# A change to a kernel

A Trainium2 kernel in Tile for eight cores. Each change is traced through the code before it is run; then its result is given, and at the end why.

## The inputs

From the reference program:

~~~python
kernel_name = 'mk_adaln_d1_jaxref_r4_e3b618'
_drawn_inputs = setup_float32
def setup_float32(seed: int=0):
    np.random.seed(seed)
    _w = jnp.asarray
    def _L0_attn_setup():
        import jax, jax.numpy as jnp
        import numpy as np
        import math
        HIDDEN = 256
        key = jax.random.key(0)
        kx, kq, kk, kv = jax.random.split(key, 4)
        B, S, H = (4, 1024, HIDDEN)
        scale = 1.0 / math.sqrt(H)
        x = jax.random.normal(kx, (B, S, H), dtype=jnp.float32)
        Wq = jax.random.normal(kq, (H, H), dtype=jnp.float32) * scale
        Wk = jax.random.normal(kk, (H, H), dtype=jnp.float32) * scale
        Wv = jax.random.normal(kv, (H, H), dtype=jnp.float32) * scale
        return {'x': x, 'Wq': Wq, 'Wk': Wk, 'Wv': Wv}
    _L0_attn_in = _L0_attn_setup()
    def _L0_ffn_setup():
        import jax, jax.numpy as jnp
        import numpy as np
        from jax import lax
        D = 256
        E = 8
        F = 1024
        TOP_K = 2
        key = jax.random.key(0)
        ks = jax.random.split(key, 8)
        s = 0.02
        return {'x': jax.random.normal(ks[0], (4, 512, D), dtype=jnp.float32), 'gate_w': jax.random.normal(ks[1], (D, E), dtype=jnp.float32) * s, 'gate_b': jnp.zeros((E,), dtype=jnp.float32), 'w1': jax.random.normal(ks[2], (E, D, F), dtype=jnp.float32) * s, 'b1': jnp.zeros((E, F), dtype=jnp.float32), 'w2': jax.random.normal(ks[3], (E, F, D), dtype=jnp.float32) * s, 'b2': jnp.zeros((E, D), dtype=jnp.float32)}
    _L0_ffn_in = _L0_ffn_setup()
    _L0_c = _w((lambda *s: np.random.randn(*s).astype(np.float32) * 0.05)(8, 256))
    _L0_wmod = _w((lambda *s: np.random.randn(*s).astype(np.float32) * 0.05)(256, 6 * 256) * 256 ** (-0.5))
    _d = {'L0_attn_x': _L0_attn_in['x'], 'L0_attn_Wq': _L0_attn_in['Wq'], 'L0_attn_Wk': _L0_attn_in['Wk'], 'L0_attn_Wv': _L0_attn_in['Wv'], 'L0_ffn_gate_w': _L0_ffn_in['gate_w'], 'L0_ffn_gate_b': _L0_ffn_in['gate_b'], 'L0_ffn_w1': _L0_ffn_in['w1'], 'L0_ffn_b1': _L0_ffn_in['b1'], 'L0_ffn_w2': _L0_ffn_in['w2'], 'L0_ffn_b2': _L0_ffn_in['b2'], 'L0_c': _L0_c, 'L0_wmod': _L0_wmod}
    _x0 = _d['L0_attn_x']
    _d['L0_attn_x'] = jax.random.normal(jax.random.fold_in(jax.random.key(0), 1), (8, 512, 256), dtype=_x0.dtype)
    del _x0
    return _d
def setup_float32(seed=0):
    import zlib
    import numpy as np
    out = dict(_drawn_inputs(seed))
    spreads = {'L0_ffn_gate_b': (0.0, 0.49), 'L0_ffn_b1': (0.0, 0.8), 'L0_ffn_b2': (0.0, 0.45)}
    factors = {'L0_ffn_w1': 2.913, 'L0_ffn_w2': 2.717}
    for name, (base, spread) in spreads.items():
        noise = np.random.default_rng([zlib.crc32(name.encode()), seed]).standard_normal(out[name].shape)
        drawn = base * np.exp(spread * noise) if base else spread * noise
        out[name] = jnp.asarray(drawn.astype(out[name].dtype))
    for name, factor in factors.items():
        out[name] = (out[name] * factor).astype(out[name].dtype)
    return out
def setup_inputs():
    return {k: jnp.asarray(v).astype(jnp.bfloat16) for k, v in setup_float32(0).items()}
~~~

## The kernel

This version passes the check below.

~~~python
import numpy as np
import ml_dtypes
import concourse.bass as bass
import concourse.tile as tile
from concourse import mybir
from concourse.libnrt import PhysicalAddress, get_dma_mask_from_physical, logical_to_physical_core_id
F32 = mybir.dt.float32
BF = mybir.dt.bfloat16
F16 = mybir.dt.float16
I32 = mybir.dt.int32
U32 = mybir.dt.uint32
ALU = mybir.AluOpType
AF = mybir.ActivationFunctionType
AX = mybir.AxisListType
ET = mybir.EngineType
PSUM = bass.MemoryType.PSUM
T, D, E, FF = 512, 256, 8, 1024
NC4 = 4
def input_shard_spec():
    ax = ("core_a", "core_b", "hbm")
    return {"L0_attn_x": (ax, None, None), "L0_c": (ax, None)}
def _consts():
    p = np.arange(128)
    ident = np.eye(128, dtype=np.float32)
    upper = (p[:, None] < p[None, :]).astype(np.float32)
    ones = np.ones((128, 128), np.float32)
    mask = np.where(p[None, :] <= p[:, None], 0.0, 1e30).astype(np.float32)
    tok = np.stack([np.repeat(p[:, None].astype(np.float32), 1, 1)[:, 0]] * 4 +
                   [np.full(128, c * 128.0, np.float32) for c in range(4)], 1)
    return np.concatenate([ident, upper, ones, mask, tok], 1).astype(ml_dtypes.bfloat16)
def kernel(tc, ins, outs):
    nc = tc.nc
    out = outs[0]
    V, A, G, PE, SP = nc.vector, nc.scalar, nc.gpsimd, nc.tensor, nc.sync
    cst_d = nc.inline_tensor(_consts(), name="cst_tab")
    from contextlib import ExitStack
    with ExitStack() as st:
        cp = st.enter_context(tc.tile_pool(name="cp", bufs=1))
        wk = st.enter_context(tc.tile_pool(name="wk", bufs=2))
        pb = st.enter_context(tc.tile_pool(name="pb", bufs=3, space=PSUM))
        pd = st.enter_context(tc.tile_pool(name="pd", bufs=1, space=PSUM))
        pt = st.enter_context(tc.tile_pool(name="pt", bufs=2, space=PSUM))
        pa = st.enter_context(tc.tile_pool(name="pa", bufs=2, space=PSUM))
        st.enter_context(tc.manual_schedule(engines={ET.PE, ET.Activation, ET.DVE}))
        def big(name="big", dt=F32, shape=None):
            return pb.tile(shape or [128, 512], dt, name=name, tag="big")
        def trp(name="tr", dt=BF, shape=None):
            return pt.tile(shape or [128, 512], dt, name=name, tag="tr")
        def acc(name="acc", dt=F32, shape=None):
            return pa.tile(shape or [128, 512], dt, name=name, tag="acc")
        cst = cp.tile([128, 520], BF, name="cst")
        x_sb = cp.tile([128, NC4, D], BF, name="x_sb")
        crow = cp.tile([1, 256], BF, name="crow")
        bsm = cp.tile([80, 128], BF, name="bsm")
        wq = cp.tile([128, 2, 256], BF, name="wq")
        wkk = cp.tile([128, 2, 256], BF, name="wkk")
        wv = cp.tile([128, 2, 256], BF, name="wv")
        wmodA = cp.tile([128, 2, 512], BF, name="wmodA")
        wmodB = cp.tile([128, 2, 1024], BF, name="wmodB")
        gw = cp.tile([128, 2, E], BF, name="gw")
        gb8 = cp.tile([128, E], BF, name="gb8")
        w1 = [cp.tile([128, 2, FF], BF, name=f"w1_{e}") for e in range(E)]
        w2 = [cp.tile([128, 8, D], BF, name=f"w2_{e}") for e in range(E)]
        wm = ins["L0_wmod"].rearrange("(k p) n -> p k n", p=128)
        A.dma_start(out=crow[:], in_=ins["L0_c"][0:1, :])
        xin = ins["L0_attn_x"][0].rearrange("(c p) d -> p c d", p=128)
        SP.dma_start(out=x_sb[:, 0:2, :], in_=xin[:, 0:2, :])
        SP.dma_start(out=x_sb[:, 2:4, :], in_=xin[:, 2:4, :])
        A.dma_start(out=wmodA[:], in_=wm[:, :, 0:512])
        SP.dma_start(out=wq[:], in_=ins["L0_attn_Wq"].rearrange("(k p) n -> p k n", p=128))
        SP.dma_start(out=wkk[:], in_=ins["L0_attn_Wk"].rearrange("(k p) n -> p k n", p=128))
        SP.dma_start(out=cst[:], in_=cst_d[:, :])
        SP.dma_start(out=wmodB[:, :, 0:768], in_=wm[:, :, 512:1280])
        SP.dma_start(out=gw[:], in_=ins["L0_ffn_gate_w"].rearrange("(k p) n -> p k n", p=128))
        SP.dma_start(out=wv[:], in_=ins["L0_attn_Wv"].rearrange("(k p) n -> p k n", p=128))
        SP.dma_start(out=gb8[:], in_=ins["L0_ffn_gate_b"][:].partition_broadcast(128))
        SP.dma_start(out=bsm[0:64, :], in_=ins["L0_ffn_b1"].rearrange("e (f p) -> (e f) p", p=128))
        SP.dma_start(out=bsm[64:80, :], in_=ins["L0_ffn_b2"].rearrange("e (m p) -> (e m) p", p=128))
        xT = cp.tile([128, 2, 512], BF, name="xT")
        for k in range(2):
            SP.dma_start_transpose(out=xT[:, k, :], in_=ins["L0_attn_x"][0][:, k * 128:k * 128 + 128])
        SP.dma_start(out=wmodB[:, :, 768:1024], in_=wm[:, :, 1280:1536])
        for e in range(E):
            SP.dma_start(out=w1[e][:], in_=ins["L0_ffn_w1"][e].rearrange("(k p) n -> p k n", p=128))
            SP.dma_start(out=w2[e][:], in_=ins["L0_ffn_w2"][e].rearrange("(f p) n -> p f n", p=128))
        ident = cst[:, 0:128]
        upper = cst[:, 128:256]
        ones = cst[:, 256:384]
        cmask = cst[:, 384:512]
        tokid = cst[:, 512:520]
        wz = cp.tile([128, 512], BF, name="wz")
        V.memset(wz[:], 0.0)
        one1 = cp.tile([1, 1], BF, name="one1")
        V.memset(one1[:], 1.0)
        epsc = cp.tile([128, 1], F32, name="epsc")
        V.memset(epsc[:], 1e-5)
        A.preload_act_table_set("natural_log_exp_and_others")
        def warm(n, cols=512):
            dm = pd.tile([128, 512], F32, name="dm", tag="dm")
            for _ in range(n):
                PE.matmul(dm[:, 0:cols], lhsT=wz[:, 0:128], rhs=wz[:, 0:cols], start=True, stop=True)
        iota = cp.tile([128, 1024], F16, name="iota")
        G.iota(iota[:], pattern=[[1, 1024]], base=0, channel_multiplier=0, allow_small_or_imprecise_dtypes=True)
        iocol = cp.tile([128, 8], F32, name="iocol")
        G.iota(iocol[:], pattern=[[128, 8]], base=0, channel_multiplier=1, allow_small_or_imprecise_dtypes=True)
        io8 = cp.tile([128, 8], F32, name="io8")
        G.iota(io8[:], pattern=[[1, 8]], base=0, channel_multiplier=0, allow_small_or_imprecise_dtypes=True)
        negone = cp.tile([128, 4], F32, name="negone")
        G.memset(negone[:], -1.0)
        euler = cp.tile([128, 4], F32, name="euler")
        G.memset(euler[:], float(np.e))
        regs_t = cp.tile([1, 25], I32, name="regs_t")
        G.memset(regs_t[:, 16:17], 1)
        clampc = cp.tile([1, 16], F32, name="clampc")
        G.memset(clampc[:, 0:8], 1.0)
        G.memset(clampc[:, 8:16], 0.0)
        v_sb = cp.tile([128, 4, 256], BF, name="v_sb")
        xgT = cp.tile([128, 2, 1536], BF, name="xgT")
        yT = cp.tile([128, 2, 1536], BF, name="yT")
        ye = [cp.tile([128, 2, 512], BF, name=f"ye{i}") for i in range(2)]
        rt = cp.tile([128, 5, 10], BF, name="rt")
        every = cp.tile([128, 4, 8, 256], BF, name="every")
        mine = cp.tile([128, 4, 256], BF, name="mine")
        warm(5)
        scp = acc("scp", shape=[128, 2])
        for k in range(2):
            PE.matmul(scp[:, k:k + 1], lhsT=crow[:, k * 128:k * 128 + 128], rhs=one1[:], start=True, stop=True)
        warm(4)
        mv = cp.tile([128, 4, 2], F32, name="mv")
        bst = cp.tile([128, 4, 6], F32, name="bst")
        rs1 = cp.tile([128, 4], F32, name="rs1")
        cc_ = cp.tile([128, 2], F32, name="cc_")
        ex = cp.tile([128, 2], F32, name="ex")
        sl = cp.tile([128, 2], F32, name="sl")
        s3 = cp.tile([128, 2, 2], BF, name="s3")
        xh = cp.tile([128, 4, 256], BF, name="xh")
        m_sb = cp.tile([128, 2, 256], BF, name="m_sb")
        def ln_rstd(dst, src):
            A.activation(dst, src, AF.Ln, bias=epsc[:])
            A.activation(dst, dst, AF.Exp, scale=-0.5)
        A.activation(ex[:], scp[:], AF.Exp, scale=-1.0)
        A.copy(cc_[:], scp[:])
        V.bn_stats(bst[:, 0, :], x_sb[:, 0, :])
        V.bn_stats(bst[:, 1, :], x_sb[:, 1, :])
        V.bn_aggr(mv[:, 0, :], bst[:, 0, :])
        V.tensor_scalar(ex[:], ex[:], 1.0, None, ALU.add)
        V.bn_aggr(mv[:, 1, :], bst[:, 1, :])
        V.reciprocal(ex[:], ex[:])
        ln_rstd(rs1[:, 0:2], mv[:, 0:2, 1])
        V.bn_stats(bst[:, 2, :], x_sb[:, 2, :])
        with tc.manual_schedule(engines={ET.Pool}):
            G.tensor_tensor(sl[:], cc_[:], ex[:], ALU.mult)
            G.tensor_tensor(s3[:, 0, :], cc_[:], ex[:], ALU.mult)
            G.tensor_tensor(s3[:, 1, :], sl[:], s3[:, 0, :], ALU.subtract)
            G.memset(xgT[:, :, 1024:1536], 0.0)
            G.memset(ye[0][:], 0.0)
        V.bn_stats(bst[:, 3, :], x_sb[:, 3, :])
        V.bn_aggr(mv[:, 2, :], bst[:, 2, :])
        V.bn_aggr(mv[:, 3, :], bst[:, 3, :])
        ln_rstd(rs1[:, 2:4], mv[:, 2:4, 1])
        mps = acc("mps", shape=[128, 12, 2])
        modc = cp.tile([128, 12], F32, name="modc")
        sa_ = [modc[:, m:m + 1] for m in range(2)]
        ca1 = [modc[:, 2 + m:3 + m] for m in range(2)]
        sb_ = [modc[:, 6 + m:7 + m] for m in range(2)]
        cb1 = [modc[:, 8 + m:9 + m] for m in range(2)]
        def modmm(lo, hi, wt, b0):
            for j in range(lo, hi):
                for k in range(2):
                    PE.matmul(mps[:, j, :], lhsT=wt[:, k, (j - b0) * 128:(j - b0) * 128 + 128],
                              rhs=s3[:, :, k], start=(k == 0), stop=(k == 1))
        def xhat1(c):
            V.tensor_scalar(xh[:, c, :], x_sb[:, c, :], mv[:, c, 0:1], rs1[:, c:c + 1], ALU.subtract, ALU.mult)
        halves = (slice(0, 256), slice(256, 512))
        hT = cp.tile([128, 2, 512], BF, name="hT")
        gT = cp.tile([128, 2, 512], BF, name="gT")
        def hpt(hf):
            hq = [(trp if hf == 0 else (big, acc)[k])("hq", dt=BF, shape=[128, 256]) for k in range(2)]
            for i in range(2):
                for k in range(2):
                    PE.transpose(hq[k][:, i * 128:i * 128 + 128], xh[:, hf * 2 + i, k * 128:k * 128 + 128], ident)
            return hq
        modmm(0, 4, wmodA, 0)
        mp = [big("mp", shape=[128, 256]) for m in range(2)]
        for m in range(2):
            for k in range(2):
                PE.matmul(mp[m][:], lhsT=wq[:, k, m * 128:m * 128 + 128], rhs=wkk[:, k, :], start=(k == 0), stop=(k == 1))
        xhat1(0)
        V.tensor_reduce(modc[:, 0:4], mps[:, 0:4, :], AX.X, ALU.add)
        xhat1(1)
        V.tensor_scalar(modc[:, 2:4], modc[:, 2:4], 1.0, None, ALU.add)
        h0 = hpt(0)
        xhat1(2)
        xhat1(3)
        A.activation(m_sb[:, 0, :], mp[0][:], AF.Copy, scale=-1.0 / 16)
        V.tensor_scalar(m_sb[:, 1, :], mp[1][:], -1.0 / 16, None, ALU.mult)
        A.activation(hT[:, 1, halves[0]], h0[1][:], AF.Identity, scale=ca1[1], bias=sa_[1])
        V.tensor_scalar(hT[:, 0, halves[0]], h0[0][:], ca1[0], sa_[0], ALU.mult, ALU.add)
        h1 = hpt(1)
        V.tensor_scalar(hT[:, 0, halves[1]], h1[0][:], ca1[0], sa_[0], ALU.mult, ALU.add)
        A.activation(hT[:, 1, halves[1]], h1[1][:], AF.Identity, scale=ca1[1], bias=sa_[1])
        def gproj(hf):
            gp = [(trp if hf == 0 else big)("gp", dt=F32, shape=[128, 256]) for m in range(2)]
            for m in range(2):
                for k in range(2):
                    PE.matmul(gp[m][:], lhsT=m_sb[:, k, m * 128:m * 128 + 128], rhs=hT[:, k, halves[hf]],
                              start=(k == 0), stop=(k == 1))
            return gp
        gsg = cp.tile([128, 2, 2], F32, name="gsg")
        gab = cp.tile([128, 2, 2], F32, name="gab")
        def clamp1(i):
            src = modc[:, 4 + 6 * i:6 + 6 * i]
            V.scalar_tensor_tensor(gab[:, i, :], src, -1.0, src, ALU.mult, ALU.max)
            V.tensor_scalar(gsg[:, i, :], src, 0.0, 0.5, ALU.is_ge, ALU.subtract)
        def clamp2(i):
            V.tensor_scalar(gab[:, i, :], gab[:, i, :], 0.25, 2.0, ALU.max, ALU.mult)
        def clamp3(i):
            V.tensor_tensor(gcl[:, i, :], gab[:, i, :], gsg[:, i, :], ALU.mult)
        gcl = cp.tile([128, 2, 2], F32, name="gcl")
        gb_ = [gcl[:, 1, m:m + 1] for m in range(2)]
        gsp = cp.tile([128, 2, 4, E], BF, name="gsp")
        gf = cp.tile([128, 2, 2, E], F32, name="gf")
        csum = cp.tile([128, 4, E], F32, name="csum")
        csm = cp.tile([128, 2, E], F32, name="csm")
        cgate = cp.tile([128, E], F32, name="cgate")
        gmn = cp.tile([128, E], F32, name="gmn")
        gc_ = cp.tile([128, 2, E], F32, name="gc_")
        ghl = cp.tile([128, 2, 2, E], BF, name="ghl")
        gag = cp.tile([128, 2, E], BF, name="gag")
        dga = cp.tile([128, 2, 128], BF, name="dga")
        wvT = cp.tile([128, 2, 264], BF, name="wvT")
        vg_sb = cp.tile([128, 4, 8], BF, name="vg_sb")
        nms = cp.tile([128, 4], F32, name="nms")
        rl = cp.tile([128, 4], F32, name="rl")
        ri = cp.tile([128, 4], F32, name="ri")
        spA, prs, pts, pps, ops, vps = {}, {}, {}, {}, {}, {}
        modmm(4, 10, wmodB, 4)
        g0 = gproj(0)
        V.tensor_reduce(modc[:, 4:10], mps[:, 4:10, :], AX.X, ALU.add)
        A.copy(gT[:, 0, halves[0]], g0[0][:])
        A.copy(gT[:, 1, halves[0]], g0[1][:])
        pool_order = st.enter_context(ExitStack())
        pool_order.enter_context(tc.manual_schedule(engines={ET.Pool}))
        V.tensor_scalar(modc[:, 8:10], modc[:, 8:10], 1.0, None, ALU.add)
        clamp1(0)
        V.tensor_tensor(gf[:], gw[:].unsqueeze(2).to_broadcast([128, 2, 2, E]),
                        modc[:, 6:10].rearrange("p (v k) -> p k v", v=2).unsqueeze(3).to_broadcast([128, 2, 2, E]), ALU.mult)
        clamp2(0)
        G.tensor_copy(gsp[:, :, 0:2, :], gf[:])
        G.tensor_tensor(gsp[:, :, 2:4, :], gf[:], gsp[:, :, 0:2, :], ALU.subtract)
        g1 = gproj(1)
        clamp3(0)
        A.copy(gT[:, 0, halves[1]], g1[0][:])
        for k in range(2):
            V.tensor_scalar(dga[:, k, :], ident, gcl[:, 0, k:k + 1], None, ALU.mult)
        A.copy(gT[:, 1, halves[1]], g1[1][:])
        def score(cs):
            sp = big("sp")
            o = 0
            for c in cs:
                n = (c + 1) * 128
                s_ = spA[c] = sp[:, o:o + n]
                o += n
                PE.matmul(s_, lhsT=gT[:, 0, c * 128:n], rhs=hT[:, 0, 0:n], start=True, stop=False)
                PE.matmul(s_[:, c * 128:n], lhsT=ident, rhs=cmask, start=False, stop=False, skip_group_check=True)
                PE.matmul(s_, lhsT=gT[:, 1, c * 128:n], rhs=hT[:, 1, 0:n], start=False, stop=True)
        def rmin(c):
            V.tensor_reduce(nms[:, c:c + 1], spA[c], AX.X, ALU.min)
        def pexp(c):
            pr = prs[c] = wk.tile([128, 512], BF, name="pr", bufs=4)
            A.activation(pr[:, 0:(c + 1) * 128], spA[c], AF.Exp, bias=nms[:, c:c + 1], scale=-1.0, accum_out=rl[:, c:c + 1])
        def pri(c):
            V.reciprocal(ri[:, c:c + 1], rl[:, c:c + 1])
        def pnorm(c):
            pn = wk.tile([128, 512], BF, name="pn", tag="pn", bufs=4)
            n = (c + 1) * 128
            V.tensor_scalar(pn[:, 0:n], prs[c][:, 0:n], ri[:, c:c + 1], None, ALU.mult)
            prs[c] = pn
        def ptm(c):
            pp = pps[c] = trp("pp")
            for b in range(c + 1):
                PE.transpose(pp[:, b * 128:b * 128 + 128], prs[c][:, b * 128:b * 128 + 128], ident)
        def ptc(c, eng=None):
            pT = pts[c] = wk.tile([128, 512], BF, name="pT", bufs=4)
            (eng or V.tensor_copy)(pT[:, 0:(c + 1) * 128], pps[c][:, 0:(c + 1) * 128])
        def vmm(p):
            vp = acc("vp")
            for c in (2 * p, 2 * p + 1):
                for k in range(2):
                    PE.matmul(vp[:, (c % 2) * 256:(c % 2) * 256 + 256], lhsT=hT[:, k, c * 128:c * 128 + 128], rhs=wvT[:, k, 0:256],
                              start=(k == 0), stop=(k == 1))
            vps[p] = vp
        def vcp(p):
            A.copy(v_sb[:, 2 * p:2 * p + 2, :], vps[p][:])
        x2 = cp.tile([128, 4, 256], F32, name="x2")
        xh2 = cp.tile([128, 4, 256], BF, name="xh2")
        mv2 = cp.tile([128, 4, 2], F32, name="mv2")
        rs2 = cp.tile([128, 4], F32, name="rs2")
        nmr = cp.tile([128, 4], F32, name="nmr")
        lg = cp.tile([128, 4, 8], F32, name="lg")
        m8 = cp.tile([128, 4, 8], F32, name="m8")
        i8 = cp.tile([128, 4, 8], U32, name="i8")
        b2s = cp.tile([128, 4, 6], F32, name="b2s")
        def pv(c, bank):
            op = ops[c] = bank("op", dt=F32, shape=[128, 264])
            PE.matmul(op[:, 0:256], lhsT=ident, rhs=x_sb[:, c, :], start=True, stop=False)
            for b in range(c + 1):
                PE.matmul(op[:, 0:256], lhsT=pts[c][:, b * 128:b * 128 + 128], rhs=v_sb[:, b, :], start=False, stop=(b == c))
        def pvg(c):
            op = ops[c]
            cs = slice(c * 128, c * 128 + 128)
            for k in range(2):
                for h in range(2):
                    PE.matmul(op[:, 256:264], lhsT=xT[:, k, cs], rhs=ghl[:, k, h, :], start=(k + h == 0), stop=False)
            for b in range(c + 1):
                PE.matmul(op[:, 256:264], lhsT=pts[c][:, b * 128:b * 128 + 128], rhs=vg_sb[:, b, :], start=False, stop=(b == c))
        def q_bn(c):
            V.bn_stats(b2s[:, c, :], ops[c][:, 0:256])
        def q_ag(c):
            V.bn_aggr(mv2[:, c, :], b2s[:, c, :])
            ln_rstd(rs2[:, c:c + 1], mv2[:, c, 1:2])
            if c == 2:
                G.tensor_scalar(nmr[:, c:c + 1], mv2[:, c, 0:1], rs2[:, c:c + 1], -1.0, ALU.mult, ALU.mult)
        def q_lg(c):
            V.scalar_tensor_tensor(lg[:, c, :], ops[c][:, 256:264], rs2[:, c:c + 1], cgate[:], ALU.mult, ALU.add)
        def q_mx(c):
            V.max(m8[:, c, :], lg[:, c, :])
        def q_ix(c):
            V.max_index(i8[:, c, :], m8[:, c, :], lg[:, c, :])
        def q_x2(c):
            A.copy(x2[:, c, :], ops[c][:, 0:256])
            if c != 2:
                G.tensor_scalar(xh2[:, c, :], x2[:, c, :], mv2[:, c, 0:1], rs2[:, c:c + 1], ALU.subtract, ALU.mult)
        def xhat(c):
            A.activation(xh2[:, c, :], x2[:, c, :], AF.Identity, scale=rs2[:, c:c + 1], bias=nmr[:, c:c + 1])
        score((0, 1))
        cps = acc("cps", shape=[128, 4, E])
        for k in range(2):
            PE.matmul(cps[:], lhsT=ones, rhs=gsp[:, k], start=(k == 0), stop=(k == 1))
        A.copy(csum[:], cps[:])
        G.tensor_tensor(csm[:], csum[:, 0:2, :], csum[:, 2:4, :], ALU.add)
        G.tensor_scalar(gmn[:], csm[:, 1, :], -1.0 / 256, None, ALU.mult)
        G.tensor_tensor(gc_[:], gf[:, :, 1, :], gmn[:].unsqueeze(1).to_broadcast([128, 2, E]), ALU.add)
        G.tensor_copy(ghl[:, :, 0, :], gc_[:])
        G.tensor_tensor(gag[:], gc_[:], gcl[:, 0, :].unsqueeze(2).to_broadcast([128, 2, E]), ALU.mult)
        G.tensor_tensor(ghl[:, :, 1, :], gc_[:], ghl[:, :, 0, :], ALU.subtract)
        G.tensor_tensor(cgate[:], csm[:, 0, :], gb8[:], ALU.add)
        rmin(0)
        wvp = [trp("wvp", dt=F32, shape=[128, 256]) for h in range(2)]
        for o in range(2):
            for h in range(2):
                PE.matmul(wvp[h][:, o * 128:o * 128 + 128], lhsT=wv[:, o, h * 128:h * 128 + 128], rhs=dga[:, o, :],
                          start=True, stop=True)
        score((3,))
        rmin(1)
        A.copy(wvT[:, 1, 0:256], wvp[1][:])
        pexp(0)
        pexp(1)
        V.tensor_copy(wvT[:, 0, 0:256], wvp[0][:])
        score((2,))
        rmin(3)
        pri(0)
        vmm(0)
        vmm(1)
        pexp(3)
        pnorm(0)
        pri(1)
        ptm(0)
        rmin(2)
        vcp(0)
        pexp(2)
        pnorm(1)
        up = big("up", shape=[128, 2, 8])
        for h in range(2):
            for o in range(2):
                PE.matmul(up[:, h, :], lhsT=wv[:, o, h * 128:h * 128 + 128], rhs=gag[:, o, :], start=(o == 0), stop=(o == 1))
        V.tensor_copy(wvT[:, :, 256:264], up[:])
        ptm(1)
        vcp(1)
        pri(3)
        ptc(0)
        vg = big("vg", shape=[128, 4, 8])
        for c in range(4):
            for k in range(2):
                PE.matmul(vg[:, c, :], lhsT=hT[:, k, c * 128:c * 128 + 128], rhs=wvT[:, k, 256:264], start=(k == 0), stop=(k == 1))
        pnorm(3)
        ptc(1)
        pv(0, big)
        ptm(3)
        V.tensor_copy(vg_sb[:], vg[:])
        pri(2)
        pv(1, big)
        pvg(0)
        pnorm(2)
        ptc(3)
        ptm(2)
        pvg(1)
        q_bn(0)
        ptc(2)
        pv(3, acc)
        pvg(3)
        q_ag(0)
        q_bn(1)
        pv(2, acc)
        pvg(2)
        q_ag(1)
        q_lg(0)
        q_x2(0)
        warm(4)
        q_bn(3)
        q_mx(0)
        q_lg(1)
        q_ag(3)
        q_ix(0)
        q_bn(2)
        q_mx(1)
        q_ag(2)
        A.preload_act_table_set("gelu_and_others")
        q_x2(1)
        q_ix(1)
        q_lg(3)
        q_mx(3)
        q_lg(2)
        q_ix(3)
        q_mx(2)
        q_x2(3)
        q_x2(2)
        xhat(2)
        q_ix(2)
        mps2 = trp("mps2", dt=F32, shape=[128, 2, 2])
        for j in range(2):
            for k in range(2):
                PE.matmul(mps2[:, j, :], lhsT=wmodB[:, k, 768 + j * 128:896 + j * 128], rhs=s3[:, :, k], start=(k == 0), stop=(k == 1))
        bps = trp("bps")
        PE.transpose(bps[:, 0:80], bsm[:], ident[0:80, 0:80])
        warm(4)
        bT = cp.tile([128, 80], F32, name="bT")
        f12b = i8[:, :, 0:2].rearrange("p c a -> p a c").unsqueeze(3).to_broadcast([128, 2, 4, 8])
        io8b = io8[:].unsqueeze(1).unsqueeze(1).to_broadcast([128, 2, 4, 8])
        oh = cp.tile([128, 2, 4, 8], BF, name="oh")
        gtm = cp.tile([128, 2, 4, 8], BF, name="gtm")
        mg = cp.tile([128, 2, 4, 8], BF, name="mg")
        V.tensor_tensor(oh[:], io8b, f12b, ALU.is_equal)
        V.tensor_tensor(mg[:, 0], oh[:, 0], oh[:, 1], ALU.add)
        V.tensor_tensor(gtm[:], io8b, f12b, ALU.is_gt)
        V.tensor_tensor(mg[:, 1], gtm[:, 0], gtm[:, 1], ALU.add)
        posp = big("posp", shape=[128, 4, 8])
        PE.matmul(posp[:], lhsT=upper, rhs=mg[:, 0], start=True, stop=False)
        for b in range(3):
            PE.matmul(posp[:, b + 1:4, :], lhsT=ones, rhs=mg[:, 0, b, :].unsqueeze(1).to_broadcast([128, 3 - b, 8]),
                      start=False, stop=False, skip_group_check=True)
        for b in range(4):
            PE.matmul(posp[:], lhsT=ones, rhs=mg[:, 1, b, :].unsqueeze(1).to_broadcast([128, 4, 8]),
                      start=False, stop=(b == 3))
        totp = big("totp", shape=[128, 2, 8])
        for b in range(4):
            PE.matmul(totp[:], lhsT=ones, rhs=mg[:, :, b, :], start=(b == 0), stop=(b == 3))
        warm(4)
        pq = cp.tile([128, 2, 4, 8], F32, name="pq")
        V.tensor_tensor(pq[:], oh[:], posp[:].unsqueeze(1).to_broadcast([128, 2, 4, 8]), ALU.mult)
        p12 = cp.tile([128, 2, 4], F32, name="p12")
        V.tensor_reduce(p12[:], pq[:], AX.X, ALU.add)
        cum = cp.tile([128, 9], F32, name="cum")
        nsum = cp.tile([128, 4], F32, name="nsum")
        V.scalar_tensor_tensor(nsum[:], p12[:, 0, :], -1.0, p12[:, 1, :], ALU.mult, ALU.subtract)
        dif = cp.tile([128, 4], F32, name="dif")
        dab = cp.tile([128, 4], F32, name="dab")
        pm = cp.tile([128, 5, 1024], BF, name="pm")
        dv = cp.tile([128, 4], F32, name="dv")
        ev = cp.tile([128, 4], F32, name="ev")
        G.tensor_tensor(dv[:], m8[:, :, 1], m8[:, :, 0], ALU.subtract)
        G.tensor_tensor(ev[:], euler[:], dv[:], ALU.pow)
        wa = cp.tile([128, 2, 4], F32, name="wa")
        wo = cp.tile([128, 2, 4, 8], F32, name="wo")
        G.tensor_scalar(dv[:], ev[:], 1.0, None, ALU.add)
        G.tensor_tensor(wa[:, 0, :], dv[:], negone[:], ALU.pow)
        G.tensor_tensor(wa[:, 1, :], ev[:], wa[:, 0, :], ALU.mult)
        G.tensor_tensor(wo[:], oh[:], wa[:].unsqueeze(3).to_broadcast([128, 2, 4, 8]), ALU.mult)
        G.tensor_tensor(rt[:, 0:4, 0:8], wo[:, 0], wo[:, 1], ALU.add)
        G.tensor_copy(rt[:, 0:4, 8], tokid[:, 0:4])
        G.tensor_copy(rt[:, 0:4, 9], tokid[:, 4:8])
        G.tensor_copy(rt[:, 4, :], rt[:, 0, :])
        G.memset(cum[:, 8:9], 1024.0)
        G.memset(ye[1][:], 0.0)
        G.memset(every[:], 0.0)
        pool_order.close()
        xps = {}
        def masks(bk, cs):
            s0 = slice(bk * 512, bk * 512 + 512)
            for c in cs:
                if c == 0 and bk == 0:
                    V.tensor_scalar(pm[:, 0, s0], iota[:, s0], p12[:, 0, 0:1], None, ALU.is_equal)
                    V.tensor_scalar(pm[:, 4, s0], iota[:, s0], p12[:, 1, 0:1], None, ALU.is_equal)
                else:
                    ab = wk.tile([128, 512], F16, name="ab", tag="pn", bufs=4)
                    A.activation(ab[:], iota[:, s0], AF.Abs, bias=nsum[:, c:c + 1], scale=2.0)
                    V.tensor_scalar(pm[:, c, s0], ab[:], dab[:, c:c + 1], None, ALU.is_equal)
        def gmm(bk):
            s0 = slice(bk * 512, bk * 512 + 512)
            xps[bk] = [(acc if bk else big)("xp_") for m in range(2)]
            seq = ((0, 0), (0, 4), (1, 1), (3, 3), (2, 2))
            for i, (c, sl_i) in enumerate(seq if bk == 0 else seq[:1] + seq[2:]):
                for m in range(2):
                    PE.matmul(xps[bk][m][:], lhsT=xh2[:, c, m * 128:m * 128 + 128], rhs=pm[:, sl_i, s0],
                              start=(i == 0), stop=(i == 4 - bk))
        def gevac(bk, m, lo=0, hi=512):
            s0 = slice(bk * 512 + lo, bk * 512 + hi)
            if m == 0:
                V.tensor_scalar(xgT[:, m, s0], xps[bk][m][:, lo:hi], cb1[m], sb_[m], ALU.mult, ALU.add)
            else:
                A.activation(xgT[:, m, s0], xps[bk][m][:], AF.Identity, scale=cb1[m], bias=sb_[m])
        fill = cp.tile([1, 8], F32, name="fill")
        why = "counts and offsets are sums of 0/1 masks, clamped"
        sregs = {}
        def load_regs(eng, et, lo, hi):
            def ld(a, b, mn, mx):
                return nc.values_load_multi_w_load_instructions(
                    regs_t[0:1, a:b], engines=(et,), min_val=mn, max_val=mx, skip_runtime_bounds_check_because=why)[1]
            *v, one = ld(lo, 17, 1, 512)
            offs = ld(17, 25, 0, 1024) if hi > 17 else []
            v = v[8 - lo:16 - lo] + v[0:8 - lo]
            sh = [eng.shape_register(i) for i in range(len(v))]
            for i in range(0, len(v), 4):
                eng.move_shape(sh[i:i + 4], [[(one, y), (one, one), (one, one), (one, one)] for y in v[i:i + 4]])
            sregs[et] = sh
            return offs
        masks(0, (0,))
        V.tensor_tensor(dif[:], p12[:, 0, :], p12[:, 1, :], ALU.subtract)
        V.tensor_scalar(fill[:], totp[0:1, 0, :], -4.0, 440.0, ALU.mult, ALU.add)
        V.scalar_tensor_tensor(dab[:], dif[:], -1.0, dif[:], ALU.mult, ALU.max)
        V.tensor_scalar(regs_t[:, 8:16], totp[0:1, 0, :], 1.0, None, ALU.max)
        V.tensor_copy(regs_t[:, 17:25], totp[0:1, 1, :])
        V.tensor_scalar(regs_t[:, 0:8], fill[:], 1.0, None, ALU.max)
        V.tensor_copy(cum[:, 0:8], totp[:, 1, :])
        V.tensor_copy(bT[:], bps[:, 0:80])
        masks(0, (1, 3, 2))
        gmm(0)
        load_regs(PE, ET.PE, 0, 17)
        masks(1, (0, 1))
        gevac(0, 0, 0, 256)
        masks(1, (3, 2))
        gevac(0, 1)
        gevac(0, 0, 256, 512)
        gmm(1)
        gevac(1, 0)
        sl_ = cp.tile([128, 8, 10], F32, name="sl_")
        stok = cp.tile([128, 8], F32, name="stok")
        sw = cp.tile([128, 8], F32, name="sw")
        sm = cp.tile([128, 8, 512], BF, name="sm")
        slps = []
        def slots_mm():
            slp = trp("slp", dt=F32, shape=[128, 8, 10])
            for j in range(8):
                nc_ = 5 if j < 4 else 4
                for c in range(nc_):
                    PE.matmul(slp[:, j, :], lhsT=pm[:, c, j * 128:j * 128 + 128], rhs=rt[:, c, :], start=(c == 0), stop=(c == nc_ - 1))
            slps.append(slp)
        def slots():
            slp = slps[0]
            V.tensor_copy(sl_[:], slp[:])
            ge_ = cp.tile([128, 8, 9], F32, name="ge_")
            V.tensor_tensor(ge_[:], iocol[:].unsqueeze(2).to_broadcast([128, 8, 9]),
                            cum[:].unsqueeze(1).to_broadcast([128, 8, 9]), ALU.is_ge)
            V.tensor_tensor(stok[:], sl_[:, :, 8], sl_[:, :, 9], ALU.add)
            oe = cp.tile([128, 8, 8], F32, name="oe")
            V.tensor_tensor(oe[:], ge_[:, :, 0:8], ge_[:, :, 1:9], ALU.subtract)
            V.tensor_tensor(oe[:], oe[:], sl_[:, :, 0:8], ALU.mult)
            V.tensor_reduce(sw[:], oe[:], AX.X, ALU.add)
        def scat(j):
            V.tensor_scalar(sm[:, j, :], iota[:, 0:512], stok[:, j:j + 1], sw[:, j:j + 1], ALU.is_equal, ALU.mult)
        xes = {0: xgT[:, :, 0:512]}
        hss = {}
        def xcopy(e):
            xe = xes[e] = wk.tile([128, 2, 512], BF, name="xe", bufs=4)
            V.tensor_copy(xe[:], xgT[:, :, bass.ds(ov[e], 512)])
        yps = {}
        b2g = cp.tile([128, 1], F32, name="b2g")
        LAG = 4
        def up_mm(e, f):
            rpe, ract, rdv = regs[e]
            if f == 0:
                hss[e] = wk.tile([128, 8, 512], BF, name="hs", bufs=3)
            hp_ = big("hp_")
            for k in range(2):
                PE.matmul(hp_[:].shape_from_register(rpe), lhsT=w1[e][:, k, f * 128:f * 128 + 128],
                          rhs=xes[e][:, k, :].shape_from_register(rpe), start=(k == 0), stop=(k == 1))
            A.activation(hss[e][:, f, :].shape_from_register(ract), hp_[:].shape_from_register(ract), AF.Gelu,
                         bias=bT[:, e * 8 + f:e * 8 + f + 1])
            if f % 2 and (e < 2 or e > 5):
                PE.matmul(dm[:].shape_from_register(fregs[e]), lhsT=wz[:, 0:128],
                          rhs=wz[:].shape_from_register(fregs[e]), start=True, stop=True)
        def down_mm(e, g):
            if g == 0:
                yps[e] = [(trp if e % 2 else acc)("yp", dt=F32) for m in range(2)]
            rpe = regs[e][0]
            for m in range(2):
                PE.matmul(yps[e][m][:].shape_from_register(rpe), lhsT=w2[e][:, g, m * 128:m * 128 + 128],
                          rhs=hss[e][:, g, :].shape_from_register(rpe), start=(g == 0), stop=(g == 7))
        y_sb = cp.tile([128, 8, 256], BF, name="y_sb")
        yp2s = {}
        def ytr(j):
            yp2 = yp2s[j] = (acc if j < 4 else trp)("yp2", dt=BF)
            for i in range(2):
                for m in range(2):
                    PE.transpose(yp2[:, i * 256 + m * 128:i * 256 + m * 128 + 128],
                                 yT[:, m, (j + i) * 128:(j + i) * 128 + 128], ident)
        def yev(j):
            (V.tensor_copy if j else A.copy)(y_sb[:, j:j + 2, :], yp2s[j][:].rearrange("p (i d) -> p i d", i=2))
        def yevac(e):
            rdv = regs[e][2]
            for m in range(1 if e == 7 else 2):
                V.tensor_scalar(ye[e % 2][:, m, :].shape_from_register(rdv), yps[e][m][:].shape_from_register(rdv),
                                bT[:, 64 + e * 2 + m:65 + e * 2 + m], gb_[m], ALU.add, ALU.mult)
            if e == 7:
                ract = regs[e][1]
                A.activation(ye[1][:, 1, :].shape_from_register(ract), yps[e][1][:].shape_from_register(ract), AF.Identity,
                             scale=gb_[1], bias=b2g[:])
            V.tensor_copy(yT[:, :, bass.ds(ov[e], 512)], ye[e % 2][:])
        load_regs(A, ET.Activation, 8, 17)
        ov = load_regs(V, ET.DVE, 8, 25)
        regs = list(zip(*(sregs[t][0:8] for t in (ET.PE, ET.Activation, ET.DVE))))
        fregs = sregs[ET.PE][8:16]
        dm = pd.tile([128, 512], F32, name="dm", tag="dm")
        for i in range(8 * E + LAG):
            if i < 8 * E:
                up_mm(i // 8, i % 8)
            if i == 2:
                gevac(1, 1)
                xcopy(1)
                xcopy(2)
                slots_mm()
                V.tensor_reduce(modc[:, 10:12], mps2[:], AX.X, ALU.add)
                clamp1(1)
                clamp2(1)
                clamp3(1)
                V.tensor_tensor(b2g[:], bT[:, 79:80], gb_[1], ALU.mult)
                slots()
                xcopy(3)
            if i >= LAG:
                e, g = (i - LAG) // 8, (i - LAG) % 8
                down_mm(e, g)
                if g == 7:
                    if e == 7:
                        ytr(0)
                        ytr(2)
                    yevac(e)
                    if e + 4 < E:
                        xcopy(e + 4)
                    if 0 < e < 5:
                        scat(2 * e - 2)
                        scat(2 * e - 1)
        fps = [big("fp", shape=[128, 256])]
        def fin(c, js):
            for j in js:
                PE.matmul(fps[c][:], lhsT=sm[:, j, c * 128:c * 128 + 128], rhs=y_sb[:, j, :], start=(j == 0), stop=(j == 7))
        yev(0)
        yev(2)
        fin(0, (0, 1))
        ytr(4)
        ytr(6)
        yev(4)
        yev(6)
        with tc.collective(replica_groups=[list(range(8))], shared_outs=[every[:]], sems=4) as cc:
            for c in range(4):
                if c:
                    fps.append(big("fp", shape=[128, 256]))
                fin(c, range(0 if c else 2, 8))
                V.tensor_tensor(mine[:, c, :], fps[c][:], x2[:, c, :], ALU.add)
            for arm in tc.SwitchCoreId([ET.Pool, ET.SP], n=256):
                rank = arm.logical % 8
                phys = [logical_to_physical_core_id(arm.logical - rank + r, arm.node_id_4) for r in range(8)]
                mask = [get_dma_mask_from_physical(p, phys[0]) for p in phys]
                if rank == 0:
                    def own(c):
                        SP.dma_start(out=out[0, c * 128:c * 128 + 128, :], in_=mine[:, c, :])
                    cc.wait_entry_barrier(synchronizes=[every[:]])
                    total = sum(bin(m).count("1") for m in mask[1:])
                    for c in range(3):
                        own(c)
                    for c in range(4):
                        cc.wait_inc(cc.sems[c], total, acquire=[every[:, c]])
                        SP.dma_start(out=out[1:8, c * 128:c * 128 + 128, :].rearrange("r p d -> p r d"), in_=every[:, c, 1:8, :])
                        if c == 0:
                            own(3)
                else:
                    pa0 = PhysicalAddress.from_phys(phys[0], node_id=arm.node_id_4)
                    for c in range(4):
                        cc.remote_dma(every[:, c, rank, :], mine[:, c, :], remote_sem=cc.sems[c], pid=pa0.pnc,
                                      routing_id=pa0.rid, dma_engine_mask=mask[rank])
~~~

## The check

Each version is built for the chip and then run in the instruction-level simulator with its race detector on. The run must end, and the outputs must be finite and agree with the reference within bounds. A version can fail by a data race, a semaphore race, a deadlock, NaN or inf, wrong values, a read of memory that it has not written, or a refusal by the build. The simulator fills memory that was never written with NaN and refuses most reads of bytes that still belong to an earlier tile. Tile gives a tile its slot at its first write; tiles of one tag take their slots in the order in which the code first writes them, while other ready work may be reordered; a deadlock over slots is found when the kernel is built.

## Change 1, to the kernel above

~~~diff
--- before.py
+++ after.py
@@ -319,7 +319,7 @@
         def q_ag(c):
             V.bn_aggr(mv2[:, c, :], b2s[:, c, :])
             ln_rstd(rs2[:, c:c + 1], mv2[:, c, 1:2])
-            if c == 2:
+            if c > 1:
                 G.tensor_scalar(nmr[:, c:c + 1], mv2[:, c, 0:1], rs2[:, c:c + 1], -1.0, ALU.mult, ALU.mult)
         def q_lg(c):
             V.scalar_tensor_tensor(lg[:, c, :], ops[c][:, 256:264], rs2[:, c:c + 1], cgate[:], ALU.mult, ALU.add)
@@ -329,7 +329,7 @@
             V.max_index(i8[:, c, :], m8[:, c, :], lg[:, c, :])
         def q_x2(c):
             A.copy(x2[:, c, :], ops[c][:, 0:256])
-            if c != 2:
+            if c < 2:
                 G.tensor_scalar(xh2[:, c, :], x2[:, c, :], mv2[:, c, 0:1], rs2[:, c:c + 1], ALU.subtract, ALU.mult)
         def xhat(c):
             A.activation(xh2[:, c, :], x2[:, c, :], AF.Identity, scale=rs2[:, c:c + 1], bias=nmr[:, c:c + 1])
@@ -675,13 +675,12 @@
                         SP.dma_start(out=out[0, c * 128:c * 128 + 128, :], in_=mine[:, c, :])
                     cc.wait_entry_barrier(synchronizes=[every[:]])
                     total = sum(bin(m).count("1") for m in mask[1:])
-                    for c in range(3):
-                        own(c)
+                    own(0)
                     for c in range(4):
                         cc.wait_inc(cc.sems[c], total, acquire=[every[:, c]])
+                        if c < 3:
+                            own(c + 1)
                         SP.dma_start(out=out[1:8, c * 128:c * 128 + 128, :].rearrange("r p d -> p r d"), in_=every[:, c, 1:8, :])
-                        if c == 0:
-                            own(3)
                 else:
                     pa0 = PhysicalAddress.from_phys(phys[0], node_id=arm.node_id_4)
                     for c in range(4):
~~~

### Trace

1. Hunks.
 - `q_ag`: `if c == 2:` becomes `if c > 1:`. The Pool write of `nmr[:, c:c + 1]` now also runs for c=3. It touches `nmr`, `mv2`, `rs2`.
 - `q_x2`: `if c != 2:` becomes `if c < 2:`. The Pool write of `xh2[:, c, :]` now runs for c=0 and 1 only. It touches `xh2`, `x2`.
 - Tail, rank 0: `own(1)` to `own(3)` move inside the wait loop, each ahead of that trip's store. It touches `mine`, `out` and the SP queue; `cc.sems` and `total` are unchanged.

2. Hunk 1, by hand. The calls are `q_ag(0)`, `q_ag(1)`, `q_ag(3)`, `q_ag(2)`.
 - Trips 0 and 1 write no `nmr`, as before. Trip 3 now runs `G.tensor_scalar(nmr[:, 3:4], mv2[:, 3, 0:1], rs2[:, 3:4], -1.0, ...)`, and trip 2 writes `nmr[:, 2:3]`.
 - Operands: all three are SBUF tiles from `cp`, so the rule that GpSimd cannot reach PSUM is met. `mv2[:, 3, :]` comes from `V.bn_aggr` and `rs2[:, 3:4]` from `ln_rstd`, both in the same call, and Tile places those waits.
 - The form is the one already used for c=2, one column over, inside `nmr`'s [128, 4].

3. Can the added Pool instruction block Pool's fixed order? Its neighbours there are the `xh2[:, 0, :]` write from `q_x2(0)` before it and the `nmr[:, 2:3]` write after it. Its inputs need `q_bn(3)` and the two Activation steps of `ln_rstd`, which wait for `pv(3, acc)` and not for any later Pool work. No cycle forms here.

4. Hunk 2, by hand. The calls are `q_x2(0)`, `q_x2(1)`, `q_x2(3)`, `q_x2(2)`, then `xhat(2)`.
 - c=0: `x2[:, 0, :]` is copied and Pool writes `xh2[:, 0, :]`.
 - c=1: the same for chunk 1.
 - c=3: `A.copy(x2[:, 3, :], ops[3][:, 0:256])` runs; the Pool write is skipped because 3 < 2 is false.
 - c=2: `x2[:, 2, :]` is copied, no Pool write.

5. Who now writes `xh2[:, 3, :]`? The only other writer is `xhat(c)`, `A.activation(xh2[:, c, :], x2[:, c, :], AF.Identity, scale=rs2[:, c:c + 1], bias=nmr[:, c:c + 1])`.
 - Its calls in the kernel body amount to one: `xhat(2)`, between `q_x2(2)` and `q_ix(2)`. The diff has three hunks and none adds `xhat(3)`; the third hunk's header reads 675 on both sides, so no line was added between hunk 2 and it.
 - `xhat1(3)` writes `xh`, a different tile. No memset of `xh2` exists. So chunk 3, 256 bf16 = 512 bytes on each of 128 partitions, has no writer, and the new `nmr[:, 3:4]` has no reader.

6. Who reads it? `gmm(0)` uses `seq = ((0, 0), (0, 4), (1, 1), (3, 3), (2, 2))`.
 - At i=0, 1, 2 it reads `xh2` chunks 0, 0, 1, which are written.
 - At i=3, (c, sl_i) = (3, 3): `lhsT=xh2[:, 3, m * 128:m * 128 + 128]`, with `rhs=pm[:, 3, 0:512]`. This reads the bytes that nobody wrote.
 - `gmm(1)` takes chunks 0, 1, 3, 2 and reads them again.

7. Could the build stop it, or older data cover it? `xh2` gets its slot from its chunk 0 write, and `cp` has `bufs=1` with a single tile of that name, so slot assignment succeeds and no earlier `xh2` generation lies underneath. The bytes hold the simulator's NaN fill. The 0/1 mask gives no shelter: a systolic sum over 128 tokens includes NaN times 0, so every column of `xps[0]` would be NaN, then `xgT` and every expert.

8. Hunk 3, by hand. SP order becomes own(0); wait 0, own(1), store 0; wait 1, own(2), store 1; wait 2, own(3), store 2; wait 3, store 3.
 - All four rows of `out[0]` are stored once. Each reads `mine[:, c, :]`, whose writer is the `V.tensor_tensor` of the c loop.
 - Does a wait now depend on rank 0's own stores? No: `cc.sems[c]` is raised by the other seven cores' `cc.remote_dma`, and those need their own `mine`, not rank 0's stores. `out[0]` and `out[1:8]` are disjoint. This hunk closes as a reordering.

9. Weighing: the tail and the `nmr` write hold. The missing write of `xh2[:, 3, :]` is certain on every schedule and every core, and is met at the fourth (c, slot) pair of `gmm(0)`. The first event is a read of never-written memory; NaN in PSUM and in the outputs is its consequence, so E is the nearest alternative label. Forecast: failure by an unwritten read.

Verdict before the run: it reads memory that it has not written, or goes out of bounds (chance of passing: 2 in 100).

### Result

The version read memory that it had not written, or went out of bounds.

~~~text
concourse.bass_interp.WorkerFailure: Worker process crashed during simulation: 1 (exit code 1), 2 (exit code 1), 3 (exit code 1), 4 (exit code 1), 5 (exit code 1), 6 (exit code 1), 7 (exit code 1), 8 (exit code 1)
Worker 1 raised RuntimeError: Attempt to read data for sbuf tensor xh2_353 (id: 83) accessed memory that's uninitialized
(The other workers' errors are in this exception's `raised`, and on stderr.)
~~~

## Trying a fix

Steps 5 and 6 found this: Worker 1's message names tensor xh2_353 (id: 83), the tile `xh2`, whose chunk 3 lost its Pool writer when `q_x2` became `if c < 2:`. The repair must supply `xhat(3)`, the reader that the new `nmr[:, 3:4]` lacks.

~~~diff
--- before.py
+++ after.py
@@ -425,4 +425,5 @@
         q_mx(2)
         q_x2(3)
+        xhat(3)
         q_x2(2)
         xhat(2)
~~~

`xhat(3)` fills all 256 columns of chunk 3 before `gmm(0)` reads them. Activation now waits for Pool's `nmr[:, 3:4]`, whose inputs and Pool predecessors need only earlier Activation work, so no cycle forms. Rounding differs slightly, as chunk 2's already does. The moved tail stores, never reached in the failed run, touch disjoint output rows; they are the main remaining risk, a small one. Chance of passing: 93 in 100.

The patched version passed the check.

The run confirms the cure: `xhat(3)` gives chunk 3 its writer, and all three hunks stay, so nothing of the change is given up. The forecast's "need only earlier Activation work" is false as written: `mv2` also comes from `V.bn_aggr`; no Activation work placed later is needed. The call could also stand beside `xhat(2)`. The "must" in "The repair must supply `xhat(3)`" is too strict: putting `if c != 2:` back in `q_x2` would also give chunk 3 a writer, but it would take back the second hunk. The patched version was not run on a chip.

## Why change 1 failed

The deciding rule is that a version can fail by a read of memory that it has not written; it comes from the check and the message. The message does not name the instruction; likely it is the matmul of the fourth pair in `gmm(0)`. Before the change, Pool's write under `if c != 2:` protected chunk 3.

A chip would be harmed: by the code, the matmuls would take leftover SBUF bytes as the activations of tokens 384 to 511 (not run).

The trace in hindsight. The trace's forecast was right. Step 5 decided it, by counting the calls of `xhat`. In `gmm(1)` the bad pair comes third, where `gmm(0)` has it fourth.

Step 8 is false in "wait 0, own(1), store 0": `cc.wait_inc` executes nothing on SP, and among rank 0's stores only those that read the buffers in `acquire=[every[:, c]]` themselves wait for the count. `own(1)` reads `mine`, so wait 0 does not hold it; the store of `every[:, 0, 1:8, :]` is held. The step's conclusion stands, and the patched version keeps that tail and passes, so the tail is not the fault.

Step 1 is false on `own(3)`: it was already inside the wait loop, after the store of trip 0, and only moves to trip 2, ahead of that trip's store; only `own(1)` and `own(2)` move into the loop. The NaN spread in step 7 was not run, because the simulator refused the read first.

To carry over. When a change narrows the condition on one writer of a chunked tile, list for every chunk index the calls that write it, and check that a helper meant to take over is really called with the index given up.
